# Cross-engine ordering around the double-buffered quantisation scalars in the pipelined cross-attention and FP8 FFN kernel

A Trainium2 kernel in raw Bass, reviewed for correctness before it was run.

## The reference

~~~python
import numpy as np
import jax
import jax.numpy as jnp
def _softmax(x, axis=-1):
    return jax.nn.softmax(x, axis=axis)
def _gelu(x):
    return jax.nn.gelu(x, approximate=True)
def _silu(x):
    return jax.nn.silu(x)
def _sigmoid(x):
    return jax.nn.sigmoid(x)
def _layernorm(x, axis=-1, eps=1e-05):
    m = jnp.mean(x, axis=axis, keepdims=True)
    v = jnp.var(x, axis=axis, keepdims=True)
    return (x - m) / jnp.sqrt(v + eps)
def _scatter_add(tgt, idx, src, axis=0):
    return tgt.at[idx].add(src)
def _segment_sum(src, seg, n):
    return jax.ops.segment_sum(src, seg, n)
kernel_name = 'mk_xattn_ffn_d1_seqx_r4_abb50d'
def setup_inputs(seed: int=0):
    np.random.seed(seed)
    _w = jnp.asarray
    def _rec_inputs():
        import jax
        import jax.numpy as jnp
        _rk = jax.random.key(seed)
        x = -0.0003929 + 0.9999 * jax.random.normal(jax.random.fold_in(_rk, 1), (16, 112, 256), jnp.float32)
        _lenS = 112 - jax.random.randint(jax.random.fold_in(_rk, 7), (16,), 0, max(1, 112 // 4) + 1, jnp.int32)
        _lenS2 = 375 - jax.random.randint(jax.random.fold_in(_rk, 8), (16,), 0, max(1, 375 // 4) + 1, jnp.int32)
        _ctx_512P = jax.random.normal(jax.random.fold_in(_rk, 11), (16, 16, 128), jnp.float32)
        _ctx_512c = jax.random.dirichlet(jax.random.fold_in(_rk, 511), 0.3 * jnp.ones((16,), jnp.float32), (16, 375))
        _ctx_512t = jnp.einsum('bsk,bkd->bsd', _ctx_512c, _ctx_512P)
        _ctx_512t = _ctx_512t * jax.lax.rsqrt(jnp.mean(jnp.square(_ctx_512t)) + 1e-12) * 0.953939
        ctx_512 = 4.13588e-05 + 0.999923 * (_ctx_512t + 0.3 * jax.random.normal(jax.random.fold_in(_rk, 611), (16, 375, 128), jnp.float32))
        return (x, ctx_512)
    x, ctx_512 = _rec_inputs()
    def _L0_xattn_setup():
        import jax, jax.numpy as jnp
        import numpy as np
        B, LQ, LK = (8, 512, 512)
        QD, KD, VD = (256, 128, 128)
        key = jax.random.key(seed)
        ks = jax.random.split(key, 9)
        s = 0.02
        return {'query': jax.random.normal(ks[0], (B, LQ, QD), jnp.float32), 'key': jax.random.normal(ks[1], (B, LK, KD), jnp.float32), 'value': jax.random.normal(ks[2], (B, LK, VD), jnp.float32), 'Wq': jax.random.normal(ks[3], (QD, QD), jnp.float32) * s, 'bq': jnp.zeros((QD,), jnp.float32), 'Wk': jax.random.normal(ks[4], (KD, QD), jnp.float32) * s, 'bk': jnp.zeros((QD,), jnp.float32), 'Wv': jax.random.normal(ks[5], (VD, QD), jnp.float32) * s, 'bv': jnp.zeros((QD,), jnp.float32)}
    _L0_xattn_all = _L0_xattn_setup()
    _L0_xattn_in = {k: v for k, v in _L0_xattn_all.items() if k in ('Wq', 'bq', 'Wk', 'bk', 'Wv', 'bv')}
    del _L0_xattn_all
    def _L0_ffn_setup():
        import jax, jax.numpy as jnp
        import numpy as np
        FP8_MAX = 448.0
        FP8 = jnp.float8_e4m3fn
        key = jax.random.key(seed)
        kx, kw, kb = jax.random.split(key, 3)
        B, S, D_in, D_out = (4, 2048, 256, 256)
        x = jax.random.normal(kx, (B, S, D_in), dtype=jnp.float32)
        w = jax.random.normal(kw, (D_out, D_in), dtype=jnp.float32) * 0.02
        weight_scale = jnp.maximum(jnp.max(jnp.abs(w)), 1e-12) / FP8_MAX
        weight = (w / weight_scale).astype(FP8)
        bias = jax.random.normal(kb, (D_out,), dtype=jnp.float32) * 0.01
        return {'x': x, 'weight': weight, 'weight_scale': weight_scale, 'bias': bias}
    _L0_ffn_all = _L0_ffn_setup()
    _L0_ffn_in = {k: v for k, v in _L0_ffn_all.items() if k in ('weight', 'weight_scale', 'bias')}
    del _L0_ffn_all
    return {'x': x, 'ctx_512': ctx_512, 'L0_xattn_Wq': _L0_xattn_in['Wq'], 'L0_xattn_bq': _L0_xattn_in['bq'], 'L0_xattn_Wk': _L0_xattn_in['Wk'], 'L0_xattn_bk': _L0_xattn_in['bk'], 'L0_xattn_Wv': _L0_xattn_in['Wv'], 'L0_xattn_bv': _L0_xattn_in['bv'], 'L0_ffn_weight': _L0_ffn_in['weight'], 'L0_ffn_weight_scale': _L0_ffn_in['weight_scale'], 'L0_ffn_bias': _L0_ffn_in['bias']}
def reference(x, ctx_512, L0_xattn_Wq, L0_xattn_bq, L0_xattn_Wk, L0_xattn_bk, L0_xattn_Wv, L0_xattn_bv, L0_ffn_weight, L0_ffn_weight_scale, L0_ffn_bias):
    import jax
    import jax.numpy as jnp
    def _L0_xattn_ref(query, key, value, Wq, bq, Wk, bk, Wv, bv):
        import jax, jax.numpy as jnp
        import numpy as np
        B, LQ, LK = (8, 512, 512)
        QD, KD, VD = (256, 128, 128)
        q = jnp.einsum('bld,de->ble', query, Wq) + bq
        k = jnp.einsum('bld,de->ble', key, Wk) + bk
        v = jnp.einsum('bld,de->ble', value, Wv) + bv
        scores = jnp.einsum('bqe,bke->bqk', q, k)
        attn = jax.nn.softmax(scores, axis=-1)
        out = jnp.einsum('bqk,bke->bqe', attn, v)
        return out
    def _L0_ffn_ref(x, weight, weight_scale, bias):
        import jax, jax.numpy as jnp
        import numpy as np
        FP8_MAX = 448.0
        FP8 = jnp.float8_e4m3fn
        amax = jnp.max(jnp.abs(x), axis=-1, keepdims=True)
        x_scale = jnp.maximum(amax, 1e-12) / FP8_MAX
        qinput = (x / x_scale).astype(FP8)
        A = qinput.astype(x.dtype) * x_scale
        Bm = weight.astype(x.dtype) * weight_scale
        out = jnp.einsum('bsk,nk->bsn', A, Bm) + bias
        return out.astype(x.dtype)
    x = x + _L0_xattn_ref(_layernorm(x, axis=-1), ctx_512, ctx_512, L0_xattn_Wq, L0_xattn_bq, L0_xattn_Wk, L0_xattn_bk, L0_xattn_Wv, L0_xattn_bv)
    x = x + _L0_ffn_ref(_layernorm(x, axis=-1), L0_ffn_weight, L0_ffn_weight_scale, L0_ffn_bias)
    return x
_drawn_inputs = setup_inputs
def setup_inputs(seed=0):
    import zlib
    import numpy as np
    out = dict(_drawn_inputs(seed))
    spreads = {'L0_xattn_bq': (0.0, 0.377), 'L0_xattn_bk': (0.0, 0.8), 'L0_xattn_bv': (0.0, 0.1)}
    factors = {'L0_ffn_bias': 5.937}
    for name, (base, spread) in spreads.items():
        noise = np.random.default_rng([zlib.crc32(name.encode()), seed]).standard_normal(out[name].shape)
        drawn = base * np.exp(spread * noise) if base else spread * noise
        out[name] = jnp.asarray(drawn.astype(out[name].dtype))
    for name, factor in factors.items():
        out[name] = (out[name] * factor).astype(out[name].dtype)
    return out
~~~

## The kernel before

This version failed with a data race:

~~~text
RaceCondition: Single-core race (core 0)
WRITE(q_step_0) without proper synchronization with prior op READ(q_step_0) which is DVE instruction #71, but this WRITE is only synchronized with DVE instructions through #70.
Prior Instruction I-798 : DVE TensorScalarPtr wait:S[rstd_2_ready]>=3 out=[dt.float32@out_scale_0_set:[[2, 112], [1, 2]]] in=[dt.float32@q_step_0_set:[[2, 112], [1, 2]], dt.float32@ws_neg_set:[[1, 112], [1, 1]], dt.float32@rstd_2_0_set:[[2, 112], [1, 2]]] op0=AluOpType.mult reverse0=False op1=AluOpType.mult reverse1=False apply_transpose=False is_tensor_scalar_addr=False is_scalar_tensor_tensor=True is_tensor_tensor_scan=False negate_second_output=False  update:S[out_scale_ready]++1
Current Instruction I-803 : DVE TensorScalarPtr wait:S[abs_max_ready]>=5 out=[dt.float32@q_step_0_set:[[2, 112], [1, 2]]] in=[dt.float32@abs_max_0_set:[[2, 112], [1, 2]], 0.0000000000008095430810031051, 0.002232142857142857] op0=AluOpType.max reverse0=False op1=AluOpType.mult reverse1=False apply_transpose=False is_tensor_scalar_addr=False is_scalar_tensor_tensor=False is_tensor_tensor_scan=False negate_second_output=False  update:S[q_step_ready]++1
~~~

~~~python
import concourse.bass as bass
from concourse import mybir
from contextlib import ExitStack
B, Q, DX = 16, 112, 256
K, DC = 375, 128
KP, KJ = 125, 3
PAIRS = B // 2
XC = DX // 128
FP8_MAX = 448.0
EPS = 1e-5
AMAX_FLOOR = 1e-12
CENTRE = -float(DX)
PAST = 2
GROUPS = (range(0, 1), range(1, 2), range(2, 4), range(4, 6), range(6, PAIRS))
def pairs_in(g):
    return slice(GROUPS[g].start, GROUPS[g].stop)
def groups_with(p):
    return sum(1 for pairs in GROUPS if pairs.start <= p.n)
class Pair:
    def __init__(self, half, k):
        self.half, self.k = half, k
    def back(self, pairs):
        return Pair(self.half, self.k - pairs)
    @property
    def n(self):
        return 2 * self.half + self.k
    @property
    def side(self):
        return self.k % 2
    @property
    def turn(self):
        return self.half + self.k // 2
    def exists(self):
        return not isinstance(self.half, int) or 0 <= self.n < PAIRS
def count(p, per=1, h=None, before=0):
    return 2 * per * p.half + (per * (p.k + PAST) + (per if h is None else h + 1) - before)
def xattn_ffn_kernel(nc, x, ctx, ctx_t, wq_t, wk_t, wv, bq, bv, w_t, w_scale, bias, out):
    fp32, bf16 = mybir.dt.float32, mybir.dt.bfloat16
    u8, u16, u32 = mybir.dt.uint8, mybir.dt.uint16, mybir.dt.uint32
    ALU, ACT, AX = mybir.AluOpType, mybir.ActivationFunctionType, mybir.AxisListType
    stack = ExitStack()
    with stack:
        def sb(name, shape, dt=fp32):
            return stack.enter_context(nc.sbuf_tensor(name, shape, dt))
        def ps(name, shape, dt=fp32):
            return stack.enter_context(nc.psum_tensor(name, shape, dt))
        def sem(name):
            return stack.enter_context(nc.semaphore(name))
        ident = sb("ident", [128, 128])
        ident_b = sb("ident_b", [128, 128], bf16)
        warm = sb("warm", [128, 512], bf16)
        wq_ts = sb("wq_ts", [128, XC, DX])
        wk_ts = sb("wk_ts", [128, XC, DC])
        bq_s = sb("bq_s", [128, XC])
        wqk = sb("wqk", [128, XC, DC])
        bqk = sb("bqk", [128, 1])
        wv_s = sb("wv_s", [128, DX])
        bv_b = sb("bv_b", [Q, DX])
        bias_b = sb("bias_b", [Q, DX])
        ws_s = sb("ws_s", [Q, 1])
        ws_neg = sb("ws_neg", [Q, 1])
        eps_s = sb("eps_s", [Q, 1])
        w8 = sb("w8", [128, XC, DX], u8)
        w_bits = sb("w_bits", [128, XC, DX], u16)
        w_mag = sb("w_mag", [128, XC, DX], u16)
        w_sign = sb("w_sign", [128, XC, DX], u16)
        w_sub = sb("w_sub", [128, XC, DX], bf16)
        w_abs = sb("w_abs", [128, XC, DX], bf16)
        w_b = sb("w_b", [128, XC, DX], bf16)
        x_s = sb("x_s", [Q, PAIRS, 2, DX])
        ctx_s = sb("ctx_s", [KP, PAIRS, 2, KJ, DC])
        ctx_ts = sb("ctx_ts", [DC, PAIRS, 2, K])
        stats_1 = sb("stats_1", [Q, PAIRS, 2, 6])
        moments_1 = sb("moments_1", [Q, PAIRS, 2, 2])
        log_var_1 = sb("log_var_1", [Q, PAIRS, 2])
        rstd_1 = sb("rstd_1", [Q, PAIRS, 2])
        def two(name, shape, dt=fp32):
            return [sb(f"{name}_{i}", shape, dt) for i in range(2)]
        xn = two("xn", [Q, 2, DX])
        xn_t = two("xn_t", [128, XC, 2 * Q])
        tq_t = two("tq_t", [DC, 2, Q])
        xb = two("xb", [Q, 2, DX])
        x1 = two("x1", [Q, 2, DX])
        x1b = two("x1b", [Q, 2, DX])
        sum_2 = two("sum_2", [Q, 2])
        xc = two("xc", [Q, 2, DX])
        square_sum = two("square_sum", [Q, 2])
        log_var_2 = two("log_var_2", [Q, 2])
        rstd_2 = two("rstd_2", [Q, 2])
        abs_max = two("abs_max", [Q, 2])
        q_step = two("q_step", [Q, 2])
        q_scale = two("q_scale", [Q, 2])
        out_scale = two("out_scale", [Q, 2])
        magnitude = two("magnitude", [Q, 2, DX], bf16)
        magic = two("magic", [Q, 2, DX], bf16)
        shifted = two("shifted", [Q, 2, DX])
        quant = two("quant", [Q, 2, DX], bf16)
        quant_t = two("quant_t", [128, XC, 2, Q], bf16)
        out_s = two("out_s", [Q, 2, DX])
        neg_max = sb("neg_max", [Q, 4])
        row_sum = sb("row_sum", [Q, 4])
        row_inv = sb("row_inv", [Q, 4])
        probs = two("probs", [Q, K])
        probs_t = two("probs_t", [KP, KJ, Q])
        pc_t = two("pc_t", [DC, Q])
        squares = sb("squares", [Q, DX])
        ps_x = ps("ps_x", [128, 512])
        ps_s = [ps(f"ps_s{i}", [128, 512]) for i in range(2)]
        ps_p = ps("ps_p", [128, 512])
        ps_o = [ps(f"ps_o{i}", [128, 512]) for i in range(2)]
        ps_q = ps("ps_q", [128, 1024], bf16)
        ps_f = ps("ps_f", [128, 512])
        wqk_in, wv_in, w8_in = sem("wqk_in"), sem("wv_in"), sem("w8_in")
        bv_in, bias_in, ws_in = sem("bv_in"), sem("bias_in"), sem("ws_in")
        x_in = [sem(f"x_in{i}") for i in range(len(GROUPS))]
        stats_ready, moments_ready = sem("stats_ready"), sem("moments_ready")
        log_var_1_ready, rstd_1_ready = sem("log_var_1_ready"), sem("rstd_1_ready")
        ctx_in = [sem(f"ctx_in{i}") for i in range(PAIRS)]
        ctx_t_in = [sem(f"ctx_t_in{i}") for i in range(PAIRS)]
        stored = [sem(f"stored{i}") for i in range(2)]
        ident_set, ident_ready, wqk_made, wqk_ready = sem("ident_set"), sem("ident_ready"), sem("wqk_made"), sem("wqk_ready")
        eps_ready, ws_ready, w_step = sem("eps_ready"), sem("ws_ready"), sem("w_step")
        warm_set, second_quant_ready = sem("warm_set"), sem("second_quant_ready")
        counted = {"dve": [], "act": [], "pool": [], "pe": []}
        def counting(engine, name, per=1):
            counted[engine].append((sem(name), per))
            return counted[engine][-1][0]
        def start_counts(engine, name):
            for s, per in counted[name]:
                engine.sem_inc(s, PAST * per)
        pc_ready = counting("dve", "pc_ready", 2)
        max_ready = counting("dve", "max_ready", 2)
        inv_ready = counting("dve", "inv_ready")
        x1_ready = counting("dve", "x1_ready", 2)
        abs_max_ready = counting("dve", "abs_max_ready")
        q_step_ready = counting("dve", "q_step_ready")
        q_scale_ready = counting("dve", "q_scale_ready")
        out_scale_ready = counting("dve", "out_scale_ready")
        magic_ready = counting("dve", "magic_ready")
        quant_t_ready = counting("dve", "quant_t_ready")
        shifted_ready = counting("dve", "shifted_ready", 2)
        out_ready = counting("dve", "out_ready", 2)
        xt_ready = counting("act", "xt_ready")
        tq_ready = counting("act", "tq_ready")
        probs_ready = counting("act", "probs_ready", 2)
        probs_t_ready = counting("act", "probs_t_ready", 2)
        xc_ready = counting("act", "xc_ready", 2)
        square_sum_ready = counting("act", "square_sum_ready", 2)
        log_var_2_ready = counting("act", "log_var_2_ready")
        rstd_2_ready = counting("act", "rstd_2_ready")
        magnitude_ready = counting("act", "magnitude_ready", 2)
        xn_ready = counting("pool", "xn_ready")
        xb_ready = counting("pool", "xb_ready")
        x1b_ready = counting("pool", "x1b_ready")
        quant_ready = counting("pool", "quant_ready")
        xt_made = counting("pe", "xt_made")
        tq_made = counting("pe", "tq_made")
        scores_made = counting("pe", "scores_made", 2)
        probs_t_made = counting("pe", "probs_t_made", 2)
        pc_made = counting("pe", "pc_made", 2)
        attn_made = counting("pe", "attn_made", 2)
        quant_t_made = counting("pe", "quant_t_made")
        linear_made = counting("pe", "linear_made")
        ctx_rows = ctx.rearrange("(n h) (p j) d -> n p h j d", h=2, j=KJ)
        ctx_cols = ctx_t.rearrange("(n h) d k -> n d h k", h=2)
        x_all = x.rearrange("(n h) q d -> q n h d", h=2)
        out_rows = out.rearrange("(n h) q d -> n q h d", h=2)
        KP0 = 112
        LAST_LAG = 5
        def pipeline(engine, steps):
            for u in range(PAIRS + LAST_LAG):
                steps(Pair(0, u))
        def in_step(u, n):
            return isinstance(u.half, int) and u.n == n
        def is_last(p):
            return isinstance(p.half, int) and p.n == PAIRS - 1
        def run(stage, p, *h):
            if p.exists():
                stage(p, *h)
        block = stack.enter_context(nc.Block())
        @block.sync
        def _(sp):
            def load_x(g):
                sp.dma_start(x_s[:, pairs_in(g)], x_all[:, pairs_in(g)]).then_inc(x_in[g], 16)
            def load_ctx_t(n):
                sp.dma_start(ctx_ts[:, n], ctx_cols[n]).then_inc(ctx_t_in[n], 16)
            def load_ctx(n):
                sp.dma_start(ctx_s[0:KP0, n], ctx_rows[n, 0:KP0]).then_inc(ctx_in[n], 16)
                sp.dma_start(ctx_s[KP0:KP, n], ctx_rows[n, KP0:KP]).then_inc(ctx_in[n], 16)
            def store(p):
                sp.wait_ge(out_ready, count(p, 2))
                sp.dma_start(out_rows[p.n], out_s[p.side][:]).then_inc(stored[p.side], 16)
            load_x(0)
            sp.dma_start(wk_ts[:], wk_t.rearrange("(c p) n -> p c n", p=128)).then_inc(wqk_in, 16)
            sp.dma_start(wq_ts[:], wq_t.rearrange("(c p) n -> p c n", p=128)).then_inc(wqk_in, 16)
            sp.dma_start(bq_s[:], bq).then_inc(wqk_in, 16)
            sp.dma_start(w8[:], w_t.rearrange("(c p) n -> p c n", p=128)).then_inc(w8_in, 16)
            load_ctx_t(0)
            load_x(1)
            sp.dma_start(bv_b[:], bv.rearrange("(a n) -> a n", a=1).broadcast_to([Q, DX])).then_inc(bv_in, 16)
            load_ctx(0)
            sp.dma_start(wv_s[:], wv).then_inc(wv_in, 16)
            load_ctx_t(1)
            load_x(2)
            load_ctx(1)
            sp.dma_start(bias_b[:], bias.rearrange("(a n) -> a n", a=1).broadcast_to([Q, DX])).then_inc(bias_in, 16)
            sp.dma_start(ws_s[:], w_scale.broadcast_to([Q, 1])).then_inc(ws_in, 16)
            load_ctx_t(2)
            load_ctx(2)
            load_x(3)
            load_ctx_t(3)
            load_ctx(3)
            load_x(4)
            for n in range(4, PAIRS):
                load_ctx_t(n)
                load_ctx(n)
            for n in range(PAIRS):
                store(Pair(0, n))
            for i in range(2):
                sp.wait_ge(stored[i], 16 * (1 + PAIRS // 2))
        @block.gpsimd
        def _(pool):
            def normalise_1(p):
                pool.wait_ge(moments_ready, groups_with(p))
                pool.wait_ge(rstd_1_ready, groups_with(p))
                pool.wait_ge(xt_made, count(p.back(2)))
                for h in range(2):
                    last = pool.tensor_scalar(xn[p.side][:, h], x_s[:, p.n, h], moments_1[:, p.n, h, 0:1],
                                              rstd_1[:, p.n, h:h + 1], ALU.subtract, ALU.mult)
                last.then_inc(xn_ready, 1)
            def add_bv(p):
                pool.wait_ge(bv_in, 16)
                pool.wait_ge(x_in[groups_with(p) - 1], 16)
                pool.wait_ge(x1_ready, count(p.back(2), 2))
                pool.tensor_tensor(xb[p.side][:], x_s[:, p.n], bv_b[:].unsqueeze(1).broadcast_to([Q, 2, DX]),
                                   ALU.add).then_inc(xb_ready, 1)
            def add_bias(p):
                pool.wait_ge(bias_in, 16)
                pool.wait_ge(x1_ready, count(p, 2))
                pool.wait_ge(out_ready, count(p.back(2), 2))
                pool.tensor_tensor(x1b[p.side][:], x1[p.side][:], bias_b[:].unsqueeze(1).broadcast_to([Q, 2, DX]),
                                   ALU.add).then_inc(x1b_ready, 1)
            def unshift(p):
                batches = 1 if is_last(p) else 2
                pool.wait_ge(shifted_ready, count(p, 2, batches - 1))
                pool.wait_ge(quant_t_made, count(p.back(2)))
                pool.tensor_tensor(quant[p.side][:, 0:batches], shifted[p.side][:, 0:batches],
                                   magic[p.side][:, 0:batches], ALU.subtract).then_inc(quant_ready, 1)
            def steps(u):
                run(add_bv, u.back(2))
                run(unshift, u.back(5))
                run(normalise_1, u)
                run(add_bias, u.back(5))
            start_counts(pool, "pool")
            for m in (ident, ident_b):
                pool.memset(m[:], 0.0).then_inc(ident_set, 1)
            for n, m in enumerate((ident, ident_b)):
                pool.wait_ge(ident_set, n + 1)
                pool.affine_select(out=m[:], in_=m[:], compare_op=ALU.not_equal, fill=1.0, base=0,
                                   pattern=[[-1, 128]], channel_multiplier=1).then_inc(ident_ready, 1)
            pipeline(pool, steps)
        @block.scalar
        def _(act):
            def take_rstd_1(g):
                act.wait_ge(moments_ready, g + 1)
                act.activation(log_var_1[:, pairs_in(g)], moments_1[:, pairs_in(g), :, 1], ACT.Ln,
                               bias=eps_s[:, 0:1]).then_inc(log_var_1_ready, 1)
                act.wait_ge(log_var_1_ready, g + 1)
                act.activation(rstd_1[:, pairs_in(g)], log_var_1[:, pairs_in(g)], ACT.Exp,
                               scale=-0.5).then_inc(rstd_1_ready, 1)
            def evict_wqk():
                act.wait_ge(wqk_made, 1)
                act.activation(wqk[:], ps_s[0][:, 0:XC * DC], ACT.Copy).then_inc(wqk_ready, 1)
            def evict_bqk():
                act.wait_ge(wqk_made, 2)
                act.activation(bqk[:], ps_s[1][:, 0:1], ACT.Copy).then_inc(wqk_ready, 1)
            def evict_xt(p):
                act.wait_ge(xt_made, count(p))
                act.wait_ge(tq_made, count(p.back(2)))
                act.activation(xn_t[p.side][:], ps_x[:, 0:XC * 2 * Q], ACT.Copy).then_inc(xt_ready, 1)
            def evict_tq(p):
                act.wait_ge(tq_made, count(p))
                act.wait_ge(wqk_ready, 2)
                act.wait_ge(scores_made, count(p.back(2), 2))
                act.activation(tq_t[p.side][:], ps_x[:, 0:2 * Q], ACT.Identity, bias=bqk[:, 0:1]).then_inc(tq_ready, 1)
            def exp(p, h):
                slot = 2 * p.side + h
                act.wait_ge(max_ready, count(p, 2, h))
                act.wait_ge(probs_t_made, count(p.back(1), 2, h))
                act.activation(probs[h][:], ps_s[h][0:Q, 0:K], ACT.Exp, bias=neg_max[:, slot:slot + 1],
                               accum_out=row_sum[:, slot:slot + 1]).then_inc(probs_ready, 1)
            def evict_probs_t(p, h):
                act.wait_ge(probs_t_made, count(p, 2, h))
                act.wait_ge(pc_made, count(p.back(1), 2, h))
                act.activation(probs_t[h][:], ps_p[0:KP, 0:KJ * Q], ACT.Copy).then_inc(probs_t_ready, 1)
            def centre_2(p, h):
                act.wait_ge(x1_ready, count(p, 2, h))
                act.wait_ge(shifted_ready, count(p.back(2), 2))
                act.activation(xc[p.side][:, h], x1[p.side][:, h], ACT.Identity,
                               bias=sum_2[p.side][:, h:h + 1], scale=CENTRE).then_inc(xc_ready, 1)
            def sum_squares(p, h):
                act.wait_ge(xc_ready, count(p, 2, h))
                act.wait_ge(square_sum_ready, count(p, 2, h, before=1))
                act.activation(squares[:], xc[p.side][:, h], ACT.Square,
                               accum_out=square_sum[p.side][:, h:h + 1]).then_inc(square_sum_ready, 1)
            def take_log_2(p):
                act.wait_ge(square_sum_ready, count(p, 2))
                act.activation(log_var_2[p.side][:], square_sum[p.side][:], ACT.Ln, bias=eps_s[:, 0:1],
                               scale=1.0 / (DX * CENTRE * CENTRE)).then_inc(log_var_2_ready, 1)
            def take_rstd_2(p):
                act.wait_ge(log_var_2_ready, count(p))
                act.wait_ge(out_scale_ready, count(p.back(2)))
                act.activation(rstd_2[p.side][:], log_var_2[p.side][:], ACT.Exp, scale=-0.5).then_inc(rstd_2_ready, 1)
            def take_magnitude(p, h):
                act.wait_ge(q_scale_ready, count(p))
                act.wait_ge(magic_ready, count(p.back(2)))
                act.activation(magnitude[p.side][:, h], xc[p.side][:, h], ACT.Abs,
                               scale=q_scale[p.side][:, h:h + 1]).then_inc(magnitude_ready, 1)
            def steps(u):
                if in_step(u, 0):
                    take_rstd_1(0)
                    evict_wqk()
                run(exp, u.back(1), 0)
                run(take_magnitude, u.back(3), 1)
                run(evict_xt, u)
                if in_step(u, 0):
                    evict_bqk()
                    take_rstd_1(1)
                run(take_log_2, u.back(4))
                run(evict_probs_t, u.back(1), 0)
                run(exp, u.back(1), 1)
                run(centre_2, u.back(2), 0)
                run(centre_2, u.back(2), 1)
                run(evict_tq, u)
                if in_step(u, 1):
                    take_rstd_1(2)
                if in_step(u, 3):
                    take_rstd_1(3)
                if in_step(u, 5):
                    take_rstd_1(4)
                run(take_rstd_2, u.back(4))
                run(sum_squares, u.back(3), 1)
                run(evict_probs_t, u.back(1), 1)
                run(sum_squares, u.back(2), 0)
                run(take_magnitude, u.back(2), 0)
            act.preload_act_table_set("natural_log_exp_and_others")
            start_counts(act, "act")
            act.wait_ge(eps_ready, 1)
            pipeline(act, steps)
        @block.vector
        def _(dve):
            def take_moments_1(g):
                dve.wait_ge(x_in[g], 16)
                for n in GROUPS[g]:
                    for h in range(2):
                        last = dve.bn_stats(stats_1[:, n, h], x_s[:, n, h])
                last.then_inc(stats_ready, 1)
                dve.wait_ge(stats_ready, g + 1)
                for n in GROUPS[g]:
                    for h in range(2):
                        last = dve.bn_aggr(moments_1[:, n, h], stats_1[:, n, h])
                last.then_inc(moments_ready, 1)
            def evict_pc(p, h):
                dve.wait_ge(pc_made, count(p, 2, h))
                dve.wait_ge(attn_made, count(p.back(1), 2, h))
                dve.tensor_copy(pc_t[h][:], ps_o[h][:, 0:Q]).then_inc(pc_ready, 1)
            def row_max(p, h):
                slot = 2 * p.side + h
                dve.wait_ge(scores_made, count(p, 2, h))
                dve.tensor_reduce(neg_max[:, slot:slot + 1], ps_s[h][0:Q, 0:K], AX.X, ALU.max,
                                  negate=True).then_inc(max_ready, 1)
            def invert_sums(p):
                at = slice(2 * p.side, 2 * p.side + 2)
                dve.wait_ge(probs_ready, count(p, 2))
                dve.reciprocal(row_inv[:, at], row_sum[:, at]).then_inc(inv_ready, 1)
            def residual_1(p, h):
                slot = 2 * p.side + h
                dve.wait_ge(attn_made, count(p, 2, h))
                dve.wait_ge(inv_ready, count(p))
                dve.wait_ge(xb_ready, count(p))
                dve.wait_ge(xc_ready, count(p.back(2), 2))
                dve.wait_ge(x1b_ready, count(p.back(2)))
                dve.scalar_tensor_tensor(x1[p.side][:, h], ps_o[h][0:Q, DC:DC + DX], row_inv[:, slot:slot + 1],
                                         xb[p.side][:, h], ALU.mult, ALU.add,
                                         accum_out=sum_2[p.side][:, h:h + 1]).then_inc(x1_ready, 1)
            def take_abs_max(p):
                dve.wait_ge(xc_ready, count(p, 2))
                dve.tensor_reduce(abs_max[p.side][:], xc[p.side][:], AX.X, ALU.max,
                                  apply_absolute_value=True).then_inc(abs_max_ready, 1)
            def take_q_step(p):
                dve.wait_ge(abs_max_ready, count(p))
                dve.tensor_scalar(q_step[p.side][:], abs_max[p.side][:], -CENTRE * AMAX_FLOOR * EPS ** 0.5,
                                  1.0 / FP8_MAX, ALU.max, ALU.mult).then_inc(q_step_ready, 1)
            def take_q_scale(p):
                dve.wait_ge(q_step_ready, count(p))
                dve.wait_ge(magnitude_ready, count(p.back(2), 2))
                dve.reciprocal(q_scale[p.side][:], q_step[p.side][:]).then_inc(q_scale_ready, 1)
            def take_out_scale(p):
                dve.wait_ge(rstd_2_ready, count(p))
                dve.scalar_tensor_tensor(out_scale[p.side][:], q_step[p.side][:], ws_neg[:, 0:1], rstd_2[p.side][:],
                                         ALU.mult, ALU.mult).then_inc(out_scale_ready, 1)
            def take_magic(p):
                dve.wait_ge(magnitude_ready, count(p, 2))
                dve.wait_ge(quant_ready, count(p.back(2)))
                dve.tensor_scalar(magic[p.side][:], magnitude[p.side][:], 1.5 * 2.0 ** -6, 2.0 ** 20,
                                  ALU.max, ALU.mult).then_inc(magic_ready, 1)
            def shift(p, h):
                dve.wait_ge(magic_ready, count(p))
                dve.scalar_tensor_tensor(shifted[p.side][:, h], xc[p.side][:, h], q_scale[p.side][:, h:h + 1],
                                         magic[p.side][:, h], ALU.mult, ALU.add).then_inc(shifted_ready, 1)
            def evict_quant_t(p):
                dve.wait_ge(quant_t_made, count(p))
                dve.wait_ge(linear_made, count(p.back(2)))
                dve.tensor_copy(quant_t[p.side][:], ps_q[:, 0:XC * 2 * Q]).then_inc(quant_t_ready, 1)
            def unshift_second(p):
                dve.wait_ge(shifted_ready, count(p, 2))
                dve.wait_ge(quant_t_made, count(p.back(2)))
                dve.tensor_tensor(quant[p.side][:, 1], shifted[p.side][:, 1], magic[p.side][:, 1],
                                  ALU.subtract).then_inc(second_quant_ready, 1)
            def residual_2(p, h):
                dve.wait_ge(linear_made, count(p))
                dve.wait_ge(x1b_ready, count(p))
                dve.wait_ge(out_scale_ready, count(p))
                dve.wait_ge(stored[p.side], 16 * (p.turn + 1))
                dve.scalar_tensor_tensor(out_s[p.side][:, h], ps_f[0:Q, h * DX:(h + 1) * DX],
                                         out_scale[p.side][:, h:h + 1], x1b[p.side][:, h],
                                         ALU.mult, ALU.add).then_inc(out_ready, 1)
            def decode_weights():
                def after(i):
                    dve.wait_ge(w_step, i)
                dve.wait_ge(w8_in, 16)
                dve.tensor_copy(w_bits[:], w8[:]).then_inc(w_step, 1)
                after(1)
                dve.tensor_scalar(w_mag[:], w_bits[:], 0x7F, 4, ALU.bitwise_and, ALU.logical_shift_left).then_inc(w_step, 1)
                dve.tensor_scalar(w_sign[:], w_bits[:], 0x80, 8, ALU.bitwise_and, ALU.logical_shift_left).then_inc(w_step, 1)
                after(2)
                dve.tensor_scalar(w_sub[:], w_mag[:], 7.0 * 2 ** 4, 2.0 ** -13, ALU.min, ALU.mult).then_inc(w_step, 1)
                after(4)
                dve.scalar_tensor_tensor(w_abs[:], w_mag[:].bitcast(bf16), 2.0 ** 120, w_sub[:],
                                         ALU.mult, ALU.max).then_inc(w_step, 1)
                after(5)
                dve.tensor_tensor(w_b[:].bitcast(u16), w_abs[:].bitcast(u16), w_sign[:],
                                  ALU.bitwise_or).then_inc(w_step, 1)
            def scale_weight_scale():
                dve.wait_ge(ws_in, 16)
                dve.tensor_scalar(ws_neg[:], ws_s[:], 1.0 / CENTRE, None, ALU.mult).then_inc(ws_ready, 1)
                dve.wait_ge(ws_ready, 1)
            def steps(u):
                if in_step(u, 0):
                    take_moments_1(0)
                    decode_weights()
                    take_moments_1(1)
                run(take_out_scale, u.back(4))
                run(evict_pc, u.back(1), 0)
                run(take_q_step, u.back(2))
                run(invert_sums, u.back(1))
                run(take_q_scale, u.back(2))
                run(row_max, u, 0)
                run(residual_2, u.back(4), 0)
                run(row_max, u, 1)
                run(residual_2, u.back(4), 1)
                run(evict_pc, u.back(1), 1)
                run(evict_quant_t, u.back(3))
                run(take_magic, u.back(2))
                run(residual_1, u.back(1), 0)
                run(residual_1, u.back(1), 1)
                run(shift, u.back(2), 0)
                run(shift, u.back(2), 1)
                if is_last(u.back(2)):
                    unshift_second(u.back(2))
                if in_step(u, 0):
                    take_moments_1(2)
                if in_step(u, 2):
                    scale_weight_scale()
                    take_moments_1(3)
                if in_step(u, 4):
                    take_moments_1(4)
                run(take_abs_max, u.back(1))
            dve.memset(warm[:], 0.0).then_inc(warm_set, 1)
            start_counts(dve, "dve")
            for i in range(2):
                dve.sem_inc(stored[i], 16)
            dve.memset(eps_s[:], EPS).then_inc(eps_ready, 1)
            pipeline(dve, steps)
        @block.tensor
        def _(pe):
            def keep_warm(products):
                for _ in range(products):
                    pe.matmul(ps_f[:], warm[:, 0:128], warm[:], start=True, stop=True)
            def transpose_x(p):
                pe.wait_ge(xn_ready, count(p))
                pe.wait_ge(tq_ready, count(p.back(1)))
                for c in range(XC):
                    for h in range(2):
                        at = (2 * c + h) * Q
                        last = pe.transpose(ps_x[:, at:at + Q], xn[p.side][:, h, 128 * c:128 * (c + 1)], ident[0:Q, 0:Q])
                last.then_inc(xt_made, 1)
            def project(p):
                pe.wait_ge(wqk_ready, 1)
                pe.wait_ge(xt_ready, count(p))
                for c in range(XC):
                    last = pe.matmul(ps_x[:, 0:2 * Q], wqk[:, c], xn_t[p.side][:, c], start=c == 0, stop=c == XC - 1)
                last.then_inc(tq_made, 1)
            def score(p, h):
                pe.wait_ge(tq_ready, count(p))
                pe.wait_ge(ctx_t_in[p.n], 16)
                pe.wait_ge(probs_ready, count(p.back(1), 2, h))
                pe.matmul(ps_s[h][0:Q, 0:K], tq_t[p.side][:, h], ctx_ts[:, p.n, h], start=True, stop=True)\
                    .then_inc(scores_made, 1)
            def transpose_probs(p, h):
                pe.wait_ge(probs_ready, count(p, 2, h))
                pe.wait_ge(probs_t_ready, count(p, 2, h, before=1))
                for j in range(KJ):
                    last = pe.transpose(ps_p[0:KP, j * Q:(j + 1) * Q], probs[h][:, j * KP:(j + 1) * KP], ident[0:Q, 0:Q])
                last.then_inc(probs_t_made, 1)
            def attend(p, h):
                pe.wait_ge(probs_t_ready, count(p, 2, h))
                pe.wait_ge(ctx_in[p.n], 32)
                pe.wait_ge(x1_ready, count(p.back(1), 2, h))
                for j in range(KJ):
                    last = pe.matmul(ps_o[h][:, 0:Q], ctx_s[:, p.n, h, j], probs_t[h][:, j], start=j == 0, stop=j == KJ - 1)
                last.then_inc(pc_made, 1)
            def value(p, h):
                pe.wait_ge(wv_in, 16)
                pe.wait_ge(pc_ready, count(p, 2, h))
                pe.matmul(ps_o[h][0:Q, DC:DC + DX], pc_t[h][:], wv_s[:], start=True, stop=True).then_inc(attn_made, 1)
            def transpose_quant(p):
                pe.wait_ge(quant_ready, count(p))
                if is_last(p):
                    pe.wait_ge(second_quant_ready, 1)
                pe.wait_ge(quant_t_ready, count(p.back(1)))
                for c in range(XC):
                    for h in range(2):
                        at = (2 * c + h) * Q
                        last = pe.transpose(ps_q[:, at:at + Q], quant[p.side][:, h, 128 * c:128 * (c + 1)], ident_b[0:Q, 0:Q])
                last.then_inc(quant_t_made, 1)
            def linear(p):
                pe.wait_ge(w_step, 6)
                pe.wait_ge(quant_t_ready, count(p))
                pe.wait_ge(out_ready, count(p.back(1), 2))
                for h in range(2):
                    for c in range(XC):
                        last = pe.matmul(ps_f[0:Q, h * DX:(h + 1) * DX], quant_t[p.side][:, c, h], w_b[:, c],
                                         start=c == 0, stop=c == XC - 1)
                last.then_inc(linear_made, 1)
            def steps(u):
                run(score, u.back(1), 0)
                run(score, u.back(1), 1)
                run(transpose_x, u)
                if in_step(u, 0):
                    make_bqk()
                    keep_warm(2)
                run(attend, u.back(2), 1)
                run(transpose_quant, u.back(4))
                run(transpose_probs, u.back(1), 0)
                run(value, u.back(2), 0)
                run(value, u.back(2), 1)
                run(project, u)
                if in_step(u, 0):
                    keep_warm(1)
                run(attend, u.back(1), 0)
                run(linear, u.back(4))
                run(transpose_probs, u.back(1), 1)
            def make_bqk():
                for e in range(XC):
                    last = pe.matmul(ps_s[1][:, 0:1], wk_ts[:, e], bq_s[:, e:e + 1], start=e == 0, stop=e == XC - 1)
                last.then_inc(wqk_made, 1)
            start_counts(pe, "pe")
            pe.wait_ge(warm_set, 1)
            keep_warm(7)
            pe.wait_ge(wqk_in, 48)
            for i in range(XC):
                for e in range(XC):
                    last = pe.matmul(ps_s[0][:, i * DC:(i + 1) * DC], wq_ts[:, e, 128 * i:128 * (i + 1)], wk_ts[:, e],
                                     start=e == 0, stop=e == XC - 1)
            last.then_inc(wqk_made, 1)
            pe.wait_ge(ident_ready, 2)
            pipeline(pe, steps)
def kernel(x, ctx_512, L0_xattn_Wq, L0_xattn_bq, L0_xattn_Wk, L0_xattn_bk, L0_xattn_Wv, L0_xattn_bv,
           L0_ffn_weight, L0_ffn_weight_scale, L0_ffn_bias):
    import numpy as np
    import concourse.bacc as bacc
    from concourse.bass_utils import run_bass_kernel_spmd
    ctx = np.asarray(ctx_512)
    arrays = {
        "x": np.asarray(x),
        "ctx": ctx,
        "ctx_t": ctx.reshape(B, KP, KJ, DC).transpose(0, 3, 2, 1).reshape(B, DC, K),
        "wq_t": np.asarray(L0_xattn_Wq).T,
        "wk_t": np.asarray(L0_xattn_Wk).T,
        "wv": np.asarray(L0_xattn_Wv),
        "bq": np.asarray(L0_xattn_bq).reshape(XC, 128).T,
        "bv": np.asarray(L0_xattn_bv),
        "w_t": np.asarray(L0_ffn_weight).T.view(np.uint8),
        "w_scale": np.asarray(L0_ffn_weight_scale).reshape(1, 1),
        "bias": np.asarray(L0_ffn_bias),
    }
    arrays = {f"in_{k}": np.ascontiguousarray(v) for k, v in arrays.items()}
    nc = bacc.Bacc("TRN2", target_bir_lowering=False, num_devices=1)
    args = [nc.dram_tensor(k, v.shape, mybir.dt.from_np(v.dtype), kind="ExternalInput").ap() for k, v in arrays.items()]
    args.append(nc.dram_tensor("out_0", (B, Q, DX), mybir.dt.float32, kind="ExternalOutput").ap())
    xattn_ffn_kernel(nc, *args)
    return run_bass_kernel_spmd(nc, [arrays], core_ids=[0]).results[0]["out_0"]
~~~

## The change

The kernel software-pipelines eight batch pairs over five engines, using hand-written semaphores and two-slot buffers. `q_step` holds the per-row quantisation step and is read twice: soon after it is written, by `take_q_scale`, and two trips later by `take_out_scale`. The change makes `take_q_step` wait until `take_out_scale` of two pairs earlier has finished, so the slot is rewritten only after its last reader is done. That closes the write-after-read race the detector reported.

~~~diff
--- before.py
+++ after.py
@@ -388,8 +388,9 @@
                 dve.tensor_reduce(abs_max[p.side][:], xc[p.side][:], AX.X, ALU.max,
                                   apply_absolute_value=True).then_inc(abs_max_ready, 1)
             def take_q_step(p):
                 dve.wait_ge(abs_max_ready, count(p))
+                dve.wait_ge(out_scale_ready, count(p.back(2)))
                 dve.tensor_scalar(q_step[p.side][:], abs_max[p.side][:], -CENTRE * AMAX_FLOOR * EPS ** 0.5,
                                   1.0 / FP8_MAX, ALU.max, ALU.mult).then_inc(q_step_ready, 1)
             def take_q_scale(p):
                 dve.wait_ge(q_step_ready, count(p))
~~~

## The check

The check is the build for the chip, then a run in the instruction-level simulator with its race detector on. The run must end, and the outputs must be finite and agree with the reference within bounds. The ways it can end:

A. it passes
B. a data race: two accesses to the same memory (SBUF, PSUM or DRAM) that nothing orders, a PSUM bank conflict among them
C. a semaphore race: a wait that different increments can meet, or an increment or clear that is not ordered with a wait and can change what the wait sees
D. deadlock or hang: instructions wait on each other for ever, whether the build finds the cycle, the simulator stops, or the run times out
E. NaN or inf turns up in an output or on the way
F. wrong values: finite, but they differ from the reference by more than the check allows
G. a read of memory that was never written or still holds another tile's data, or an access out of bounds
H. the build refuses the kernel: no space, an operand or instruction that the hardware rules do not allow, or a check of the builder such as low-precision accumulation
I. the chip stops the program with an error

## The review, before the run

**The reported race.** `take_q_step(p)` and `take_out_scale(p-2)` both run in DVE trip p+2, with `take_out_scale` first. `count(p.back(2))` is k+1 and `out_scale_ready` starts at 2. Pairs 0 and 1 therefore pass at once, and pair 2 needs 3, which is the first `take_out_scale`. The wait looks back in DVE order, so it cannot block itself, and it covers instruction #71. The race on `q_step` is closed.

**Other two-slot buffers, taking same-engine reuse as needing a semaphore.**
- `abs_max`: `xc_ready` leads back to `x1_ready(p)`, which is later than `take_q_step(p-2)`. Safe.
- `q_scale`: `magnitude_ready(p-2)` covers ACT, and `abs_max_ready(p)` covers `shift(p-2)`. Safe.
- `out_scale`: rewritten in trip p+4, last read in trip p+2. The `abs_max_ready(p+1)` wait in trip p+3 covers it. For pair 7, the `magic_ready` wait in trip 9 does.
- `magic`, `shifted`: `quant_ready(p-2)` covers both. The last pair's split between Pool and DVE uses disjoint halves.
- `xc`: `take_log_2(p-2)` waits for `sum_squares(p-2,1)` before `centre_2(p)`. Safe.
- `square_sum`, `log_var_2`, `rstd_2`, `neg_max`, `row_sum`, `row_inv`: each is ordered through `xc_ready`, `square_sum_ready`, `out_scale_ready`, `probs_ready` or `max_ready`.
- PSUM: `ps_o[h]` alternates through `pc_ready`, `attn_made` and `x1_ready`. `ps_s[h]` uses `max_ready` then `probs_ready`. `ps_x`, `ps_p`, `ps_q` and `ps_f` each have one writer held by the reader's semaphore. No two engines share a bank at once.
- `out_s`: `stored` starts at 16 and `16 * (p.turn + 1)` asks for exactly the previous store. Safe.

**Progress past the old stopping point.** The old run stopped at the third action of DVE trip 4, so nothing later in that trip is known to run. Counting DVE instructions confirms the place: 26 in the preamble and trip 0, then 8, 22 and 14 for trips 1 to 3. That makes `abs_max(2)` #70 and `take_out_scale(0)` #71.

Later in trip 4, `residual_1(3, 0)` executes `dve.wait_ge(x1b_ready, count(p.back(2)))`. For pair 1 that is 1+2+1 = 4. The semaphore starts at 2, and `add_bias(0)` makes it 3, so `add_bias(1)` must run.

Pool reaches `add_bias(1)` in its trip 6, through `run(add_bias, u.back(5))`. In that trip `run(normalise_1, u)` comes first, with pair 6, and Pool's waits are taken in program order.

`normalise_1(6)` executes `pool.wait_ge(moments_ready, groups_with(p))`. The group starts are 0, 1, 2, 4 and 6, so the value is 5. The fifth increment comes only from `take_moments_1(4)`. DVE calls it under `if in_step(u, 4)`, after both `residual_1` and both `shift` calls of that same trip.

The circle is DVE `residual_1(3,0)` → Pool `add_bias(1)` → Pool `normalise_1(6)` → DVE `take_moments_1(4)` → DVE `residual_1(3,0)`. `moments_ready` has no starting credit, and nothing else increments either semaphore. `rstd_1_ready >= 5` depends on the same moments.

The earlier groups escape. `residual_1(2)` in trip 3 needs `add_bias(0)`, which sits behind `normalise_1(5)`. That needs only group 3, computed in DVE trip 2. `residual_1(1)` is met by the initial count of 2. This explains how the old run could get as far as trip 4.

**Numerics, shapes, build.** The edit adds one wait and leaves arithmetic, access patterns and allocations unchanged. Nothing new can be refused.

The place that deserves least trust is the position of `take_moments_1(4)` relative to `residual_1` in DVE trip 4, against the order of `normalise_1` and `add_bias` on Pool.

Chances: A 4%, B 3%, C 1%, D 89%, E 0.5%, F 1%, G 0.5%, H 0.5%, I 0.5%.

Forecast: D

## The result

The version deadlocked.

~~~text
DeadlockException: Deadlock detected!
simulate(): machine quiescent with 18 timeline(s) still parked — deadlock:
  core 0 I-1401: parked on DeviceAcquire { device: Engine { engine: PE, component: WAIT_STAGE }, role: OTHER, parts: DeviceParts { mask: 65535, mode: 0 } }
  core 0 I-1401: parked on SemWait { wait: SyncWait { sync_type: semaphore, id: 145, ant_name: Some("x1_ready"), wait_mode: sem_ge_imm, wait_value: Some(11), wait_reg: None }, receive_overhead_ns: 29 }
  core 0 I-1402: parked on DeviceAcquire { device: Engine { engine: PE, component: WAIT_STAGE }, role: OTHER, parts: DeviceParts { mask: 65535, mode: 0 } }
  core 0 I-1403: parked on DeviceAcquire { device: Engine { engine: PE, component: WAIT_STAGE }, role: OTHER, parts: DeviceParts { mask: 65535, mode: 0 } }
  core 0 I-1406: parked on DeviceAcquire { device: Engine { engine: PE, component: WAIT_STAGE }, role: OTHER, parts: DeviceParts { mask: 65535, mode: 0 } }
  core 0 I-185: parked on SemWait { wait: SyncWait { sync_type: semaphore, id: 112, ant_name: Some("moments_ready"), wait_mode: sem_ge_imm, wait_value: Some(5), wait_reg: None }, receive_overhead_ns: 8 }
  core 0 I-438: parked on SemWait { wait: SyncWait { sync_type: semaphore, id: 145, ant_name: Some("x1_ready"), wait_mode: sem_ge_imm, wait_value: Some(11), wait_reg: None }, receive_overhead_ns: 4 }
  core 0 I-840: parked on SemWait { wait: SyncWait { sync_type: semaphore, id: 165, ant_name: Some("x1b_ready"), wait_mode: sem_ge_imm, wait_value: Some(4), wait_reg: None }, receive_overhead_ns: 7 }
  core 0 I-844: parked on DeviceAcquire { device: Engine { engine: DVE, component: WAIT_STAGE }, role: OTHER, parts: DeviceParts { mask: 65535, mode: 0 } }
  core 0 I-92: parked on SemWait { wait: SyncWait { sync_type: semaphore, id: 153, ant_name: Some("out_ready"), wait_mode: sem_ge_imm, wait_value: Some(8), wait_reg: None }, receive_overhead_ns: 0 }
  Core 0: DVE waits for PL, PL waits for DVE.
  Core 0: DVE is stuck at I-840 (TensorScalarPtr, kernel.py:383): x1b_ready (Sem165) is 3 and must be >= 4. PL I-191 (TensorTensor, kernel.py:241) would add 1, but comes 4 instructions after I-185, where PL is stuck; 6 more instructions would add to it.
  Core 0: PL is stuck at I-185 (EventSemaphore, just before kernel.py:228): moments_ready (Sem112) is 4 and must be >= 5. DVE I-860 (BNStatsAggregate, kernel.py:361) would add 1, but comes 13 instructions after I-840, where DVE is stuck.
[cut]
~~~

## The repair

A later version passed the same check. Against the failing version:

~~~diff
--- before.py
+++ after.py
@@ -334,9 +334,9 @@
                 run(evict_tq, u)
                 if in_step(u, 1):
                     take_rstd_1(2)
-                if in_step(u, 3):
+                if in_step(u, 2):
                     take_rstd_1(3)
-                if in_step(u, 5):
+                if in_step(u, 4):
                     take_rstd_1(4)
                 run(take_rstd_2, u.back(4))
                 run(sum_squares, u.back(3), 1)
@@ -471,10 +471,11 @@
                     unshift_second(u.back(2))
                 if in_step(u, 0):
                     take_moments_1(2)
+                if in_step(u, 1):
+                    take_moments_1(3)
                 if in_step(u, 2):
                     scale_weight_scale()
-                    take_moments_1(3)
-                if in_step(u, 4):
+                if in_step(u, 3):
                     take_moments_1(4)
                 run(take_abs_max, u.back(1))
             dve.memset(warm[:], 0.0).then_inc(warm_set, 1)
~~~

## Which parts matter

Each of these was run through the same check:

- only the part of the repair at lines 337 to 339 (from `if in_step(u, 3):`) of the failing version: deadlocked, as before
- only the part of the repair at lines 474 to 477 (from `if in_step(u, 2):`) of the failing version: deadlocked, as before

## Why

**The fault.** Three engines run their own program in order, and the order of work around group 4 of the first layernorm makes a circle. The added wait in `take_q_step` is not part of it.

- **DVE, trip 4.** `run(residual_1, u.back(1), 0)` is pair 3. It executes `dve.wait_ge(x1b_ready, count(p.back(2)))`, and pair 1 gives 1 + 2 + 1 = 4. Later in the same trip, under `if in_step(u, 4):`, stands `take_moments_1(4)`.
- **Pool, trip 6.** `run(normalise_1, u)` is pair 6. It executes `pool.wait_ge(moments_ready, groups_with(p))`; the groups start at 0, 1, 2, 4 and 6, so the value is 5. After it stands `run(add_bias, u.back(5))`, which is pair 1.

`x1b_ready` starts at 2 and `add_bias(0)` makes it 3. Only `add_bias(1)` can make it 4, and Pool reaches that only after `normalise_1(6)`. The fifth `moments_ready` increment comes only from `take_moments_1(4)`, which DVE reaches only after `residual_1(3, 0)`.

So DVE waits for Pool and Pool waits for DVE. The tool says the same: "x1b_ready (Sem165) is 3 and must be >= 4" and "moments_ready (Sem112) is 4 and must be >= 5".

The other parked waits follow from this. `x1_ready` 11 is pair 3, half 0: PE is held in `attend(4, 0)` and ACT in `centre_2(3, 0)`. `out_ready` 8 is `store` of pair 1.

**A second circle through ACT.** `normalise_1(6)` also needs `rstd_1_ready` at 5. ACT makes that increment in `take_rstd_1(4)` in its trip 5, after `run(centre_2, u.back(2), 0)`, which is pair 3. That call waits for `x1_ready` 11, which is `residual_1(3, 0)` again. Even with early moments, DVE waits for Pool, Pool for ACT and ACT for DVE.

**Why it showed only now.** These lines are the same in the version before. That run stopped at the race on `q_step` in DVE trip 4. There `take_q_step(2)` stands ahead of `residual_1(3, 0)` in program order. The added wait cured that race and let the run reach the deadlock.

**The repair.** The DVE part moves `take_moments_1(4)` to trip 3, ahead of `residual_1(3, 0)`. The ACT part moves `take_rstd_1(4)` to trip 4, ahead of `centre_2(3, 0)`. Each breaks one of these two circles. With the ACT part alone the moments are still behind `residual_1(3, 0)`. With the DVE part alone the second circle remains. Both alone deadlocked.

With both, the latest `residual_1` ahead of `take_moments_1(4)` on DVE is that of pair 2. That needs `add_bias(0)`, which stands behind `normalise_1(5)`, and of the groups this needs only the first four. The chain ends, so this is a cure of the order and not a silencing of the check.

**What is not settled.** The repair also moves group 3 one trip earlier on both engines. By code order group 3 was in no circle. In the failing version its moments are in DVE trip 2, where the latest `residual_1` ahead of them is that of pair 1, whose `x1b_ready` wait of 2 is met at the start. Moving only group 4 on both engines should therefore be enough (not run). `scale_weight_scale()` keeps its trip and plays no part. The message for the DVE-only run is not shown, so the circle through ACT rests on code order and on that run's failure.

## On a chip

It would hang on a chip too, because each wait can be met only by an instruction behind another blocked wait. This rests on the code order and on the Trainium skill, whose page "PSUM — Partial Sum Buffer" calls the ScalarE, VectorE and GpSimdE queues strict FIFO, and whose page "Debugging Trainium Hangs" lists unsatisfiable semaphore waits as a cause of hangs.

## The review in hindsight

The forecast and the cause were right. The deciding step was to ask what the earlier run had never reached: "nothing later in that trip is known to run". From there the review put numbers to `x1b_ready` (4) and `moments_ready` (5) and placed `add_bias(1)` behind `normalise_1(6)` and `take_moments_1(4)` behind `residual_1(3, 0)`. The tool named exactly those two values and engines.

There is one gap. "`rstd_1_ready >= 5` depends on the same moments" is true, but it treats that wait as a mere consequence of the first circle. ACT's own order was not checked: in trip 5 `run(centre_2, u.back(2), 0)` precedes `take_rstd_1(4)`, and `centre_2(3, 0)` needs `residual_1(3, 0)`. That is a second circle, visible in the ACT `steps` list. A fix drawn from the review alone could move only the moments on DVE, and that part alone still deadlocked.

## What to carry to other kernels

When a change cures a race that stopped the run early, everything after the old stopping point is untested; trace the waits there with numbers, even if the change does not touch them. In a hand-scheduled pipeline, for each wait find the one instruction that gives the last increment, and look at every wait ahead of it on its own engine until the chain ends or closes. When one instruction waits on several semaphores, follow each producer separately, since breaking one circle can leave another through a different engine.
